# A change to a kernel

A Trainium2 kernel in raw Bass. Each change is traced through the code before it is run; then its result is given, and at the end why.

## The inputs

From the reference program:

~~~python
kernel_name = 'mk_perceiver_d1_seqx_r4_5a2f39'
~~~

The reference program's inputs, by name, type and shape:

~~~text
x: float32 [2, 256, 512]
ctx_2048: float32 [2, 4096, 512]
itok_BxS_0_1023: int32 [2, 256]
L0_xattn_W_kvc: float32 [512, 128]
L0_xattn_W_dq: float32 [512, 192]
L0_xattn_W_uq: float32 [192, 2048]
L0_xattn_W_qr: float32 [192, 1024]
L0_xattn_W_uk: float32 [128, 2048]
L0_xattn_W_kr: float32 [128, 64]
L0_xattn_W_uv: float32 [128, 2048]
L0_xattn_W_o: float32 [2048, 512]
L0_attn_Wq: float32 [512, 1024]
L0_attn_Wk: float32 [512, 512]
L0_attn_Wv: float32 [512, 512]
L0_attn_Wo: float32 [1024, 512]
L0_ffn_w_gate: float32 [1408, 512]
L0_ffn_w_up: float32 [1408, 512]
L0_ffn_w_down: float32 [512, 1408]
L0_ffn_up_reorder_index: int32 [512]
L0_ffn_down_reorder_index: int32 [1408]
~~~

## The kernel

This version passes the check below. Parts that the changes do not touch are left out, as marked.

~~~python
from contextlib import ExitStack
import numpy as np
import concourse.bass as bass
from concourse import mybir
F32 = mybir.dt.float32
BF16 = mybir.dt.bfloat16
I32 = mybir.dt.int32
U32 = mybir.dt.uint32
ALU = mybir.AluOpType
ACT = mybir.ActivationFunctionType
AX = mybir.AxisListType
P = 128
B, S, D = 2, 256, 512
LK = 4096
NT = B * S // P
TPB = S // P
DC = D // P
H, HD, KVC, QC, R = 16, 128, 128, 192, 64
QLO, QHI = P, QC - P
LOOKBACK = 8
WIN = LOOKBACK + 1
GQ = P // H
NG = P // GQ
GK = WIN * GQ
# ... lines 25 to 31 stand in the diff
ASCALE = 256.0 ** -0.5
VW = 66
FI = 1408
NB = FI // P
FCH = [(0, 3), (3, 3), (6, 3), (9, 2)]
NCH = len(FCH)
FW = 3 * P
NPC = NB + D // P
# ... lines 40 to 44 left out
NP = H // 2
NHG = H // HG
# ... lines 47 to 51 left out
        self.t, self.free, self.done, self.read = t, free, done, read
class Banks:
    def __init__(self, tensors, done, read):
        self.tensors, self.done, self.read = tensors, done, read
# ... lines 56 to 67 left out
class Own:
    def __init__(self, sem):
        self.sem, self.n = sem, 0
    def inc(self, ins):
        self.n += 1
        ins.then_inc(self.sem, 1)
# ... lines 74 to 79 left out
def qsteps(ti, place):
    first = sum(map(sum, QSTEPS[:ti])) + sum(QSTEPS[ti][:place])
    return range(first, first + QSTEPS[ti][place])
def qtops(ti, place):
    return [(j + 2) // 3 for j in qsteps(ti, place) if (j == 0 or j % 3 == 1) and (j + 2) // 3 < NPC]
def turned(ti, point):
    def out(t, place):
        return [j // 3 - 1 for j in qsteps(t, place) if j and j % 3 == 0]
# ... lines 88 to 91 left out
    return [p for place in {1: (0, 1), 2: (2, 3), 3: (4, 5), 4: (6, 7, 8)}[point] for p in out(ti, place)]
# ... lines 93 to 96 left out
class Arena:
    def __init__(self, nc, at):
        self.nc, self.at = nc, at
    def put(self, name, shape, dt=F32):
        size = int(np.prod(shape[1:])) * (2 if dt == BF16 else 4)
        t = self.nc.alloc_sbuf_tensor_at(name, shape, dt, offset=self.at)
        self.at += (size + 31) // 32 * 32
        return t
def build(nc, a, out):
    with ExitStack() as es:
        T, A, V, G, SP = nc.tensor, nc.scalar, nc.vector, nc.gpsimd, nc.sync
        def sem(name):
            return es.enter_context(nc.semaphore(name))
        banks = Banks([es.enter_context(nc.psum_tensor(f"ps{i}", [P, 512], F32)) for i in range(7)],
                      [sem(f"s_ps_done{i}") for i in range(7)], [sem(f"s_ps_read{i}") for i in range(7)])
        obank = Banks([es.enter_context(nc.psum_tensor("psO", [P, 512], F32))], [sem("s_po_done")], [sem("s_po_read")])
        at, ot_at = banks.slots, obank.slots
        m = Arena(nc, (nc.sbuf_base + 31) // 32 * 32)
        ident, identb = m.put("ident", [P, P]), m.put("identb", [P, P], BF16)
# ... lines 116 to 123 stand in the diff
        tri = m.put("tri", [P, P])
        at_rows = m.at
        cg, wkj = m.put("cg", [P, WIN * D]), m.put("wkj", [P, WIN * 2 * R])
        at_quant = m.at
        at_wr0 = m.at
        wr = [m.put("wr0", [P, FI])]
        wr.append(m.put("wr1", [P, FI]))
        at_wr2 = m.at
        wr.append(m.put("wr2", [P, FI]))
        at_wm = m.at
        wm = [m.put(f"wm{i}", [P, FI], BF16) for i in range(2)]
        at_fold = m.at
        gq, uq_hi = m.put("gq", [P, NP * PW]), m.put("uq_hi", [P, NP * P])
        at_vo = m.at
        vo = m.put("vo", [P, H * D])
# ... lines 139 to 146 stand in the diff
        kn = m.put("kn", [P, NG * KVC])
        at_pt = m.at
        pt = [m.put(f"pt{i}", [P, 4 * P]) for i in range(2)]
        at_pr = m.at
        pr = [m.put(f"pr{i}", [P, 4 * GK]) for i in range(4)]
        sm = [m.put(f"sm{i}", [P, 12]) for i in range(4)]
        at_oc = m.at
        oc = m.put("oc", [P, P * H])
        at_scores = m.at
        qc = m.put("qc", [P, 2 * P])
        ct = [m.put(f"ct{i}", [P, DC * 3 * P]) for i in range(2)]
        kc = m.put("kc", [P, NG * GK + GN - GK])
        at_kr = m.at
        kr = m.put("kr", [P, NG * GK + GN - GK])
        m.at = at_kr + 4 * HG * D
# ... lines 162 to 168 stand in the diff
        m = Arena(nc, at_qa)
        wo = [m.put(f"wo{g}", [HD, HG * D]) for g in range(2)]
        wo += [Arena(nc, at_kr).put("wo2", [HD, HG * D]), Arena(nc, at_wr0).put("wo3", [HD, HG * D])]
        m = Arena(nc, at_wr2)
        tw = [m.put(f"tw{i}", [P, PW + 2 * P]) for i in range(2)]
        kt9 = Arena(nc, at_pr).put("kt9", [P, WIN * 2 * R])
        m = Arena(nc, at_wm)
        uvT = [m.put(f"uvT{i}", [P, HG * HD]) for i in range(2)]
        m = Arena(nc, at_rows)
        wk, wv = m.put("wk", [P, DC * NKV * AD]), m.put("wv", [P, DC * NKV * AD])
# ... lines 179 to 182 left out
        wq = m.put("wq", [P, DC * NH * AD])
        assert m.at <= at_vo
        m = Arena(nc, at_vo)
        wao = m.put("wao", [P, 8 * D])
# ... lines 187 to 202 left out
        sn, kn2 = m.put("sn", [P, NH * AD]), m.put("kn2", [P, NKV * P])
        qT, kT = [m.put(f"qT{i}", [P, NKV * P]) for i in range(2)], [m.put(f"kT{i}", [P, NKV * P]) for i in range(3)]
        v1 = [m.put(f"v{i}", [P, NKV * VW]) for i in range(NT)]
        g, t = [m.put(f"g{i}", [P, FW]) for i in range(2)] + [g2, g3], m.put("t", [P, FI])
        ty = m.put("ty", [P, THALF[0][1] * P])
        rden = [m.put(f"rden{i}", [P, 2 * REP]) for i in range(2)]
        assert m.at <= nc.sbuf_usable_end
        qrows = nc.dram_tensor("q_rows", (NB, P, 2 * D), BF16).ap()
# ... lines 211 to 217 stand in the diff
        put_wb, put_sc = [sem(f"s_put_wb{i}") for i in range(3)], sem("s_put_sc")
        stored = sem("s_stored")
        s_var, s_rstd, s_hN = sem("s_var"), sem("s_rstd"), sem("s_hN")
        s_var_s, s_rstd_s, s_hN_s = sem("s_var_s"), sem("s_rstd_s"), sem("s_hN_s")
        s_var_f, s_rstd_f, s_xscale = sem("s_var_f"), sem("s_rstd_f"), sem("s_xscale")
        s_idx, s_eg, s_zero, s_msk = sem("s_idx"), sem("s_eg"), sem("s_zero"), sem("s_msk")
        s_wqs, s_wkj, s_exp, s_rec, s_prob = (sem(n) for n in ("s_wqs", "s_wkj", "s_exp", "s_rec", "s_prob"))
        s_identb, s_v1, s_srot, s_sn = sem("s_identb"), sem("s_v1"), sem("s_srot"), sem("s_sn")
        s_px, s_tri = sem("s_px"), sem("s_tri")
        s_wtop, s_wmag, s_wadd, s_wout, s_wsc = (sem(n) for n in ("s_wtop", "s_wmag", "s_wadd", "s_wout", "s_wsc"))
# ... lines 228 to 236 left out
        def by_hq(buf, h0, n, step=1):
            return buf[:].rearrange("p (q h) -> p h q", h=H)[:, h0:h0 + (n - 1) * step + 1:step, :]
# ... lines 239 to 246 left out
        def matmuls(parts):
            for o, terms in parts:
                for n, (l, rh) in enumerate(terms):
                    ins = T.matmul(o, l, rh, start=n == 0, stop=n == len(terms) - 1)
            return ins
        def pe_query_transposes(j):
            g = 2 * j // HG
            ps = take(("uq", j))
            for i, k in enumerate(("uq_lo", "uq_lo", "uq_hi")):
# ... lines 256 to 258 left out
                ins = T.transpose(ps.t[:, i * P:(i + 1) * P], src, ident[:])
# ... lines 260 to 263 left out
            for i in range(2):
                ins = T.transpose(ps.t[:, i * P:(i + 1) * P], uk[:, (2 * j + i) * HD:(2 * j + i + 1) * HD], ident[:])
# ... lines 266 to 277 left out
        def pe_value_transposes(g):
            ps = take(("uv", g))
            T.wait_ge(ld_w[g]["uv"], 16)
            for i in range(HG):
                h = g * HG + i
                ins = T.transpose(ps.t[:, i * P:(i + 1) * P], uv[:, h * HD:(h + 1) * HD], ident[:])
# ... lines 284 to 291 left out
        def pe_h_transpose(key, made, no):
            ps = take(key)
            T.wait_ge(made, no + 1)
            for k in range(DC):
                ins = T.transpose(ps.t[:, k * P:(k + 1) * P], hN[:, k * P:(k + 1) * P], ident[:])
            ins.then_inc(ps.done[0], 1)
        def pe_window_transposes(ti, s):
            for jj in range(3):
                ps = take(("wt", ti, 3 * s + jj))
                for k in range(DC):
                    o = (3 * s + jj) * D + k * P
                    ins = T.transpose(ps.t[:, k * P:(k + 1) * P], cg[:, o:o + P], ident[:])
                ins.then_inc(ps.done[0], 1)
        def pe_key_latents(ti, s):
# ... lines 306 to 309 left out
            matmuls([(ps.t[:, 0:3 * P], [(wkvc[:, k * KVC:(k + 1) * KVC], cb[:, k * 3 * P:(k + 1) * 3 * P])
                                         for k in range(DC)])]).then_inc(ps.done[0], 1)
        def pe_output_projection(ti, turn):
            po = take(("xo", ti), obank)
            if ti == 0:
                T.wait_ge(*at["vo", H - 2].read)
                T.wait_ge(*at["vo", H - 1].read)
            for n in range(4):
                T.wait_ge(*at["oc", ti, n].read)
            ov = oc[:].rearrange("p (q h) -> p h q", h=H)
            for h in range(H):
                if turn and h == H // 2:
                    pe_turn(turned(ti + 1, 4))
                ins = T.matmul(po.t[:], ov[:, h, :], vo[:, h * D:(h + 1) * D], start=h == 0, stop=h == H - 1)
# ... lines 324 to 326 left out
        def pe_turn(pieces):
            for p in pieces:
                T.wait_ge(s_wout, p + 1)
                T.wait_ge(s_identb, 1)
                for n, (o, blocks) in enumerate(halves(p)):
                    ps = take(("wq", p, n))
# ... lines 333 to 336 left out
        def pe_cross(ti):
            T.wait_ge(ld["cg"], 16 * (ti + 1))
            pe_window_transposes(ti, 0)
            for s in range(3):
# ... lines 341 to 344 left out
                if ti == 0 and s == 0:
                    T.wait_ge(ld["wkvc"], 16)
# ... lines 347 to 353 left out
            if ti == 0:
                T.wait_ge(ld["qtab"], 16 * NT)
                ps = take("qtabT")
                for k in range(NT):
                    ins = T.transpose(ps.t[:, k * P:(k + 1) * P], qtab[:, k * P:(k + 1) * P], ident[:])
# ... lines 359 to 361 left out
            if ti == 0:
                T.wait_ge(ld["wdq"], 32)
            matmuls([(pq.t[:, n * P:(n + 1) * P], [(wdq[:, (2 * k + n) * P:(2 * k + n + 1) * P], hT[:, k * P:(k + 1) * P])
# ... lines 365 to 368 left out
            for s in range(3):
                ps = take(("kr", ti, s))
                T.wait_ge(*at["kl", ti, s].read)
                kv = kc[:, 0:NG * GK].rearrange("p (g j q) -> p j g q", g=NG, j=WIN)
# ... lines 373 to 378 left out
            for m in range(2):
                for key, lo, hi in (("qr", wq_lo, wq_hi), ("qa", gq_lo, gq_hi)):
# ... lines 381 to 391 left out
            for n in range(4):
                ps = take(("kn", ti, n))
                for i in range(4):
                    g = 4 * n + i
                    ins = T.transpose(ps.t[0:GK, i * P:(i + 1) * P], kc[:, g * GK:(g + 1) * GK], ident[:])
                ins.then_inc(ps.done[0], 1)
            pe_turn(turned(ti, 3))
            for n in range(4):
                T.wait_ge(*at["qa", ti, n].read)
# ... lines 401 to 417 stand in the diff
                pe_output_projection(ti - 1, True)
            else:
                pe_turn(turned(0, 4) + turned(0, 5))
            for n in range(4):
                T.wait_ge(*at["kn", ti, n].read)
            pe_weights_transposed(ti, 0)
            for n in range(4):
                if n < 3:
# ... lines 426 to 431 left out
        def pe_weights_transposed(ti, n):
            ps = take(("pT", ti, n))
            T.wait_ge(s_prob, 4 * ti + n + 1)
            for i in range(4):
                ins = T.transpose(ps.t[0:GK, i * P:(i + 1) * P], pr[n][:, i * GK:(i + 1) * GK], ident[:])
            ins.then_inc(ps.done[0], 1)
        def pe_project_queries(i, n):
            ps = take(("sq", i, n))
            if i == 0 and n == 0:
                T.wait_ge(ld["wq"], 16)
            matmuls([(ps.t[:], [(hT[:, k * P:(k + 1) * P], wq[:, k * 1024 + n * 512:k * 1024 + (n + 1) * 512])
                                for k in range(DC)])]).then_inc(ps.done[0], 1)
        def pe_project_keys(i):
            ps = take(("sk", i))
            T.wait_ge(*at["shT", i].read)
            if i == 0:
                T.wait_ge(ld["wk"], 16)
            matmuls([(ps.t[:], [(hT[:, k * P:(k + 1) * P], wk[:, k * 512:(k + 1) * 512]) for k in range(DC)])]).then_inc(ps.done[0], 1)
        def pe_project_values(i):
            ps = take(("sv", i))
            if i == 0:
                T.wait_ge(ld["wv"], 16)
            matmuls([(ps.t[:], [(hT[:, k * P:(k + 1) * P], wv[:, k * 512:(k + 1) * 512]) for k in range(DC)])]).then_inc(ps.done[0], 1)
        def pe_project_transposes(i):
            for n in range(2):
                ps = take(("skT", i, n))
                T.wait_ge(s_sn, 3 * i + 1)
                for j in range(4):
                    ins = T.transpose(ps.t[:, j * P:(j + 1) * P], kn2[:, (4 * n + j) * P:(4 * n + j + 1) * P], ident[:])
                ins.then_inc(ps.done[0], 1)
            for n in range(2):
                ps = take(("sqT", i, n))
                T.wait_ge(s_sn, 3 * i + n + 2)
                for j in range(4):
                    ins = T.transpose(ps.t[:, j * P:(j + 1) * P], sn[:, (4 * n + j) * P:(4 * n + j + 1) * P], ident[:])
# ... lines 467 to 471 left out
        def pe_scores(i, u):
# ... lines 473 to 478 left out
            for n, (kh, kt) in enumerate(unit_blocks(i, u)):
                for r in range(REP):
                    h = slice(r * AD, (r + 1) * AD)
# ... lines 482 to 485 left out
        def pe_values(i, u):
# ... lines 487 to 493 left out
            for pair in range(khs[0] // 2, khs[-1] // 2 + 1):
                y = take(("y", i, pair))
                matmuls([(y.t[:, (2 * j + r) * VW:(2 * j + r + 1) * VW],
                          [(x[:, r * 512 + n * P:r * 512 + (n + 1) * P], v1[kt][:, kh * VW:(kh + 1) * VW])
                           for n, (kh, kt) in enumerate(blocks) if kh == 2 * pair + j])
                         for j in range(2) for r in range(REP)]).then_inc(y.done[0], 1)
        def pe_attention_transposes(i):
            for n in range(2):
                ps = take(("yT", i, n))
                T.wait_ge(*at["y", i, 3].read)
                for j in range(4):
                    ins = T.transpose(ps.t[:, j * P:(j + 1) * P], yn[:, (4 * n + j) * P:(4 * n + j + 1) * P], ident[:])
                ins.then_inc(ps.done[0], 1)
        def pe_attention_out(i):
            ps = take(("so", i))
            if i == 0:
                T.wait_ge(ld["wao"], 16)
            for n in range(2):
                T.wait_ge(*at["yT", i, n].read)
            matmuls([(ps.t[:], [(yT[:, k * P:(k + 1) * P], wao[:, k * D:(k + 1) * D]) for k in range(8)])]).then_inc(ps.done[0], 1)
# ... lines 514 to 531 left out
        def pe_t_transposes(i):
            for n, (o, blocks) in enumerate(THALF):
# ... lines 534 to 547 left out
        def tensor_program():
            T.wait_ge(ld["ident"], 16)
# ... lines 550 to 556 left out
            for ti in range(NT):
# ... lines 558 to 563 left out
            pe_turn(turned(NT, 0))
            pe_output_projection(NT - 1, False)
# ... lines 566 to 635 left out
        def act_swap():
            hf = R // 2
            A.wait_ge(ld["wqr"], 48)
# ... lines 639 to 654 left out
        def act_cross(ti):
# ... lines 656 to 678 left out
            if ti == 0:
                A.wait_ge(s_zero, 2)
            for s in range(3):
                ps = at["kr", ti, s]
                copy_out(kr[:, 0:NG * GK].rearrange("p (g j q) -> p j g q", g=NG, j=WIN)[:, 3 * s:3 * s + 3], ps,
                         ps.t[:, 0:3 * P].rearrange("p (j g q) -> p j g q", j=3, g=NG))
            act_turned(turned(ti, 1))
            act_quant(qtops(ti, 2) + qtops(ti, 3))
            for n in range(4):
                ps = at["qa", ti, n]
                copy_out(by_hq(qa, 8 * (n // 2) + n % 2, 4, 2), ps, ps.t[:].rearrange("p (h q) -> p h q", h=4))
# ... lines 690 to 692 left out
            for n in (0, 2):
                ps = at["kn", ti, n]
                copy_out(kn[0:GK, n * 512:(n + 1) * 512], ps, ps.t[0:GK, :])
# ... lines 696 to 702 left out
            if ti == NT - 1:
                A.wait_ge(*at["qc", NT - 1].done)
# ... lines 705 to 709 left out
            for n in range(4):
# ... lines 711 to 713 left out
                copy_out(pt[n % 2][0:GK, :], ps, ps.t[0:GK, :])
            act_quant([p for p in qtops(ti, 9) + qtops(ti, 10) if p in late])
        def act_quant(pieces):
            for p in pieces:
# ... lines 718 to 720 left out
                for k in range(segs):
                    act.inc(A.activation(w[:, k * n:(k + 1) * n], w[:, k * n:(k + 1) * n], ACT.Copy, scale=s[:, 4 + k:5 + k]))
# ... lines 723 to 726 left out
        def act_turned(pieces):
            for p in pieces:
                last = at["wq", p, len(halves(p)) - 1]
                A.wait_ge(*last.done)
                for n, (o, blocks) in enumerate(halves(p)):
                    ps = at["wq", p, n]
# ... lines 733 to 744 left out
        def act_unit(i, u):
            no = unit_no(i, u)
            x = px[no % 3]
            if no == 0:
                A.wait_ge(*ot_at["xo", NT - 1].done)
            if no >= 3:
                v, w = [(j, n) for j in range(NT) for n in range(units(j))][no - 3]
# ... lines 752 to 777 left out
        def act_t_magnitude(i):
            A.wait_ge(s_ttop, i + 1)
            if i:
                A.wait_ge(s_tq, 2 * i)
            for o, blocks in THALF:
                e = slice(o * P, (o + blocks) * P)
                A.activation(tm[:, e], t[:, e], ACT.Abs, scale=ts[i % 2][:, 4:5]).then_inc(s_tmag, 1)
        def act_t_transposed(i):
            if i:
                A.wait_ge(*ot_at["pd", i - 1].done)
# ... lines 788 to 796 stand in the diff
            for ti in range(NT):
                act_cross(ti)
            A.wait_ge(*at["kn", NT - 1, 3].done)
            act_project_values(0)
            act_turned(turned(NT, 0))
            act_h_transposed(1)
            act_project_transposes(0)
            act_unit(0, 0)
# ... lines 805 to 850 left out
        def dve_layer_norm(xin, st, hN, var, rstd, made, no):
            dve.inc(V.bn_stats(st[:, 0:6], xin))
            V.wait_ge(dve.sem, dve.n)
            dve.inc(V.bn_aggr(st[:, 6:8], st[:, 0:6]))
            V.wait_ge(dve.sem, dve.n)
            V.tensor_scalar(st[:, 8:9], st[:, 7:8], EPS, None, ALU.add).then_inc(var, 1)
            V.wait_ge(rstd, no + 1)
            V.tensor_scalar(hN[:], xin, st[:, 6:7], st[:, 9:10], ALU.subtract, ALU.mult).then_inc(made, 1)
        def dve_rope(ps, heads, cs, sn_, ra_, rb_, signal):
# ... lines 860 to 864 left out
            V.tensor_tensor(av, xv, cs.unsqueeze(1).to_broadcast([P, heads, AD]), ALU.mult).then_inc(signal, 1)
            V.tensor_tensor(bv[:, :, 0:hf], xv[:, :, hf:2 * hf], sn_[:, 0:hf].unsqueeze(1).to_broadcast([P, heads, hf]),
                            ALU.mult).then_inc(signal, 1)
            V.tensor_tensor(bv[:, :, hf:2 * hf], xv[:, :, 0:hf], sn_[:, hf:2 * hf].unsqueeze(1).to_broadcast([P, heads, hf]),
                            ALU.mult).then_inc(ps.read[0], 1)
        def dve_output_projection(ti):
            xin, po = x1[:, ti * D:(ti + 1) * D], ot_at["xo", ti]
            V.wait_ge(*po.done)
            V.tensor_tensor(xin, po.t[:], xin, ALU.add).then_inc(po.read[0], 1)
        def dve_indices():
            V.wait_ge(ld["segi"], 16)
            V.wait_ge(ld["bstart"], 16)
            dve.inc(V.tensor_copy(seg[:], segi[:]))
            V.wait_ge(dve.sem, dve.n)
            dve.inc(V.tensor_scalar(beg[:], seg[:], -float(LOOKBACK), 0.0, ALU.add, ALU.max))
            V.wait_ge(dve.sem, dve.n)
            dve.inc(V.tensor_scalar(beg[:], beg[:], float(LK - WIN), None, ALU.min))
            V.wait_ge(dve.sem, dve.n)
# ... lines 883 to 893 stand in the diff
            V.wait_ge(ld["wkr"], 48)
            V.wait_ge(ld["kt9"], 16)
            for c in range(2):
                dve.inc(V.tensor_tensor(wv4[:, :, c, :], tv[:, :, c, :], wkr[:, c * R:(c + 1) * R].unsqueeze(1).to_broadcast([P, WIN, R]),
                                        ALU.mult))
            V.wait_ge(dve.sem, dve.n)
            dve.inc(V.tensor_tensor(wv4[:, :, 0, :], wv4[:, :, 0, :], wv4[:, :, 1, :], ALU.add))
            V.wait_ge(dve.sem, dve.n)
# ... lines 902 to 905 left out
        def dve_cross(ti):
            for s in range(4):
                if s == 1:
                    xin = x1[:, ti * D:(ti + 1) * D]
                    if ti:
                        V.wait_ge(*at["hT", ti - 1].done)
                    else:
                        V.wait_ge(ld["x1"], 16)
# ... lines 914 to 922 left out
                                    ps.t[:].rearrange("p (k q) -> p k q", k=DC))
                if s:
                    ps = at["kl", ti, s - 1]
                    if ti:
                        V.wait_ge(*at["kn", ti - 1, 3].done)
                    copy_in(kc[:, 0:NG * GK].rearrange("p (g j q) -> p j g q", g=NG, j=WIN)[:, 3 * s - 3:3 * s], ps,
                            ps.t[:, 0:3 * P].rearrange("p (j g q) -> p j g q", j=3, g=NG))
                dve_quant(ti, s)
# ... lines 931 to 951 stand in the diff
            for n in range(4):
                ps = at["qr", ti, n]
                V.wait_ge(*ps.done)
                V.tensor_tensor(by_hq(qr, 8 * (n // 2) + n % 2, 4, 2), ps.t[:].rearrange("p (h q) -> p h q", h=4),
                                qtabT[:, ti * P:(ti + 1) * P].unsqueeze(1).to_broadcast([P, 4, P]), ALU.mult).then_inc(ps.read[0], 1)
                if n % 2:
                    dve_quant(ti, 4 + n // 2)
            for n in (1, 3):
                ps = at["kn", ti, n]
                copy_in(kn[0:GK, n * 512:(n + 1) * 512], ps, ps.t[0:GK, :])
            if ti == NT - 1:
                dve_self_norm(0)
            for n in range(4):
                p, s, ps = pr[n], sm[n], at["sc", ti, n]
                sv = ps.t[:, 0:4 * GN].rearrange("p (g k) -> p g k", g=4)[:, :, 0:GK]
# ... lines 967 to 970 left out
                dve.inc(V.tensor_reduce(s[:, 0:4], sv, AX.X, ALU.max))
                V.wait_ge(dve.sem, dve.n)
                V.tensor_tensor(pv, sv, s[:, 0:4].unsqueeze(2).to_broadcast([P, 4, GK]), ALU.subtract).then_inc(ps.read[0], 1)
                dve_quant(ti, 6 + n)
                V.wait_ge(s_exp, 4 * ti + n + 1)
                dve.inc(V.tensor_reduce(s[:, 4:8], pv, AX.X, ALU.add))
# ... lines 977 to 986 left out
        def dve_piece_top(p):
# ... lines 988 to 996 left out
            dve.inc(V.tensor_reduce(s[:, 0:segs], sv, AX.X, ALU.max, apply_absolute_value=True))
            V.wait_ge(dve.sem, dve.n)
            dve.inc(V.reciprocal(s[:, 2:2 + segs], s[:, 0:segs]))
            V.tensor_scalar(wsc[:, o:o + segs], s[:, 0:segs], -1.0 / FP8_MAX, None, ALU.mult).then_inc(s_wsc, 1)
            V.wait_ge(dve.sem, dve.n)
            V.tensor_scalar(s[:, 4:4 + segs], s[:, 2:2 + segs], FP8_MAX, None, ALU.mult).then_inc(s_wtop, 1)
        def dve_piece_round(p):
# ... lines 1004 to 1006 left out
            V.scalar_tensor_tensor(w, x, 1.5 * 2.0 ** 14, w, ALU.max, ALU.add).then_inc(s_wadd, 1)
        def dve_piece_out(p):
# ... lines 1009 to 1011 left out
            V.scalar_tensor_tensor(x, x, 1.5 * 2.0 ** 14, w, ALU.max, ALU.subtract).then_inc(s_wout, 1)
        def dve_quant(ti, place):
            for j in qsteps(ti, place):
# ... lines 1015 to 1022 left out
        def dve_self_norm(i):
            if i:
                V.wait_ge(*at["shT", i - 1].done)
            else:
                V.wait_ge(*at["hT", NT - 1].done)
            dve_layer_norm(x1[:, i * D:(i + 1) * D], st_s, hN, s_var_s, s_rstd_s, s_hN_s, i)
        def dve_self_rope(i, n):
            cos, sin = tab[:, i * P:i * P + AD], tab[:, i * P + AD:i * P + 2 * AD]
# ... lines 1031 to 1039 left out
        def dve_values(i, pair):
# ... lines 1041 to 1045 left out
            dve.inc(V.reciprocal(rd[:], y.t[:, AD:AD + (2 * REP - 1) * VW + 1:VW]))
            V.wait_ge(dve.sem, dve.n)
            V.tensor_tensor(yn[:, pair * 256:(pair + 1) * 256].rearrange("p (h d) -> p h d", d=AD), yv[:, :, 0:AD],
                            rd[:].unsqueeze(2).to_broadcast([P, 2 * REP, AD]), ALU.mult).then_inc(y.read[0], 1)
# ... lines 1050 to 1053 left out
        def dve_attention_add(i):
            ps, xo = at["so", i], x1[:, i * D:(i + 1) * D]
            V.wait_ge(*ps.done)
            V.tensor_tensor(xo, ps.t[:], xo, ALU.add).then_inc(ps.read[0], 1)
        def dve_x_norm(i):
            w, xin = xs[i % 2], x1[:, i * D:(i + 1) * D]
# ... lines 1060 to 1062 left out
            dve.inc(V.bn_stats(st_f[:, 0:6], xin))
            V.wait_ge(dve.sem, dve.n)
            dve.inc(V.bn_aggr(st_f[:, 6:8], st_f[:, 0:6]))
# ... lines 1066 to 1068 left out
            V.tensor_scalar(st_f[:, 8:9], st_f[:, 7:8], EPS, None, ALU.add).then_inc(s_var_f, 1)
            dve.inc(V.tensor_scalar(xf[:], xin, st_f[:, 6:7], None, ALU.subtract))
# ... lines 1071 to 1073 left out
            dve.inc(V.tensor_reduce(w[:, 0:1], xf[:], AX.X, ALU.max, apply_absolute_value=True))
            V.wait_ge(dve.sem, dve.n)
            dve.inc(V.reciprocal(w[:, 1:2], w[:, 0:1]))
            V.wait_ge(dve.sem, dve.n)
            V.tensor_scalar(w[:, 4:5], w[:, 1:2], FP8_MAX * 2.0 ** 20, None, ALU.mult).then_inc(s_xtop, 1)
            dve.inc(V.tensor_scalar(w[:, 2:3], w[:, 1:2], FP8_MAX, None, ALU.mult))
            V.wait_ge(dve.sem, dve.n)
            dve.inc(V.tensor_scalar(xy[:], xf[:], w[:, 2:3], None, ALU.mult))
            V.wait_ge(s_rstd_f, i + 1)
            V.tensor_scalar(w[:, 3:4], w[:, 0:1], st_f[:, 9:10], -1.0 / FP8_MAX, ALU.mult, ALU.mult).then_inc(s_xscale, 1)
        def dve_x_round(i):
            V.wait_ge(s_xmag, i + 1)
            V.wait_ge(s_xscale, i + 1)
            dve.inc(V.scalar_tensor_tensor(xy[:], xm[:], ROUND, xy[:], ALU.max, ALU.add))
# ... lines 1088 to 1090 left out
            V.scalar_tensor_tensor(xq[:], xm[:], ROUND, xy[:], ALU.max, ALU.subtract).then_inc(s_xq, 1)
        def dve_up(i):
# ... lines 1093 to 1098 left out
            for c in range(NCH):
# ... lines 1100 to 1104 left out
                V.scalar_tensor_tensor(g[c][:, 0:n], ps.t[:, 0:n], xs[i % 2][:, 3:4], wsg[:, o:o + n],
                                       ALU.mult, ALU.mult).then_inc(ps.read[0], 1)
                ps = at["pu", i, c]
                V.wait_ge(*ps.done)
                V.scalar_tensor_tensor(t[:, o:o + n], ps.t[:, 0:n], xs[i % 2][:, 3:4], wsu[:, o:o + n],
                                       ALU.mult, ALU.mult).then_inc(ps.read[0], 1)
        def dve_gates(i):
            for c in range(NCH):
# ... lines 1113 to 1115 left out
                V.tensor_tensor(t[:, o:o + n], t[:, o:o + n], g[c][:, 0:n], ALU.mult).then_inc(s_gated, 1)
                V.wait_ge(s_gated, NCH * i + c + 1)
                dve.inc(V.tensor_reduce(tops[:, c:c + 1], t[:, o:o + n], AX.X, ALU.max, apply_absolute_value=True))
        def dve_t_top(i):
# ... lines 1120 to 1124 left out
            dve.inc(V.tensor_reduce(w[:, 0:1], tops[:], AX.X, ALU.max))
            V.wait_ge(dve.sem, dve.n)
            dve.inc(V.reciprocal(w[:, 3:4], w[:, 0:1]))
            V.wait_ge(dve.sem, dve.n)
            V.tensor_scalar(w[:, 4:5], w[:, 3:4], FP8_MAX * 2.0 ** 20, None, ALU.mult).then_inc(s_ttop, 1)
            dve.inc(V.tensor_scalar(w[:, 1:2], w[:, 3:4], FP8_MAX, None, ALU.mult))
            dve.inc(V.tensor_scalar(w[:, 2:3], w[:, 0:1], -1.0 / FP8_MAX, None, ALU.mult))
        def dve_t_round(i):
# ... lines 1133 to 1135 left out
            for n, (o, blocks) in enumerate(THALF):
                e, y = slice(o * P, (o + blocks) * P), ty[:, 0:blocks * P]
# ... lines 1138 to 1140 left out
                dve.inc(V.tensor_scalar(y, t[:, e], w[:, 1:2], None, ALU.mult))
                V.wait_ge(s_tmag, 2 * i + n + 1)
                V.wait_ge(dve.sem, dve.n)
                dve.inc(V.scalar_tensor_tensor(y, tm[:, e], ROUND, y, ALU.max, ALU.add))
                V.wait_ge(dve.sem, dve.n)
                V.scalar_tensor_tensor(tq[:, e], tm[:, e], ROUND, y, ALU.max, ALU.subtract).then_inc(s_tq, 1)
        def dve_finish(i):
            po, xin = ot_at["pd", i], x1[:, i * D:(i + 1) * D]
# ... lines 1149 to 1152 left out
            V.wait_ge(*po.done)
            V.scalar_tensor_tensor(ot[:], po.t[:], ts[i % 2][:, 2:3], wsd[:], ALU.mult, ALU.mult).then_inc(po.read[0], 1)
            V.wait_ge(*po.read)
            V.tensor_tensor(ot[:], ot[:], xin, ALU.add).then_inc(s_ot, 1)
        def vector_program():
            dve_indices()
            V.wait_ge(ld["ident"], 16)
            V.tensor_copy(identb[:], ident[:]).then_inc(s_identb, 1)
# ... lines 1161 to 1166 stand in the diff
            dve_self_rope(0, 0)
            dve_self_rope(0, 1)
            dve_self_rope(0, 2)
            dve_self_norm(1)
            dve_output_projection(NT - 1)
            dve_project_transposes(0)
            dve_self_rope(1, 0)
            dve_self_rope(1, 1)
# ... lines 1175 to 1238 left out
        def pool_rstd(st, var, rstd, no):
            G.wait_ge(var, no + 1)
            G.tensor_tensor(st[:, 9:10], st[:, 8:9], half[:], ALU.pow).then_inc(rstd, 1)
        def pool_gather(ti):
            if ti == 0:
                G.wait_ge(s_idx, 2)
            else:
                G.wait_ge(*at["wt", ti - 1, 8].done)
            G.indirect_dma_start(cg[:], None, a["ctx"].rearrange("b s d -> (b s) d"),
                                 bass.IndirectOffsetOnAxis(ap=idxc[:, ti:ti + 1], axis=0)).then_inc(ld["cg"], 16)
        def pool_cross(ti):
            pool_rstd(st, s_var, s_rstd, ti)
            if ti == 0:
                G.wait_ge(*at["vo", H - 1].done)
                G.memset(kr[:, NG * GK:], 0.0).then_inc(s_zero, 1)
                for p in range(3):
                    pool_rows(p)
            if ti + 1 < NT:
                pool_gather(ti + 1)
            for place in range(4):
                pool_quant(ti, place)
            pool_quant(ti, 4)
            pool_quant(ti, 5)
            if ti == NT - 1:
                pool_rstd(st_s, s_var_s, s_rstd_s, 0)
            for n in range(4):
                pv = pr[n][:].rearrange("p (g k) -> p g k", g=4)
                G.wait_ge(s_rec, 4 * ti + n + 1)
                G.tensor_tensor(pv, pv, sm[n][:, 8:12].unsqueeze(2).to_broadcast([P, 4, GK]), ALU.mult).then_inc(s_prob, 1)
            for place in range(6, 11):
                pool_quant(ti, place)
        def pool_rows(p):
            if p >= 3:
                G.wait_ge(s_wout, p - 2)
            else:
                G.wait_ge(ld["di"], 16)
            G.indirect_dma_start(wr[p % 3][:, 0:2 * D], None, a["w_gu"],
                                 bass.IndirectOffsetOnAxis(ap=di[:, p:p + 1], axis=0)).then_inc(ld_wr[p % 3], 16)
        def pool_quant(ti, place):
            for j in qsteps(ti, place):
                if j and j % 3 == 0 and j // 3 + 2 < NB:
                    pool_rows(j // 3 + 2)
        def pool_self_rope(i, n):
# ... lines 1282 to 1285 left out
            G.wait_ge(s_srot, 2 * j + 2)
            G.wait_ge(*ps.read)
            if n == 0:
                if i:
                    G.wait_ge(*at["skT", i - 1, 1].done)
                G.tensor_tensor(kn2[:].rearrange("p (h c d) -> p h c d", h=8, c=2), av.unsqueeze(2).to_broadcast([P, 8, 2, AD]),
                                bv.unsqueeze(2).to_broadcast([P, 8, 2, AD]), ALU.add).then_inc(s_sn, 1)
            else:
                if i:
                    G.wait_ge(*at["sqT", i - 1, n - 1].done)
                G.tensor_tensor(sn[:, (n - 1) * 512:n * 512], sa[j % 2][:], sbb[j % 2][:], ALU.add).then_inc(s_sn, 1)
        def pool_mask(i, u):
            no = unit_no(i, u)
            G.wait_ge(s_px, no + 1)
            if no == 0:
                G.wait_ge(ld["tri"], 16)
            if i % TPB:
                x = px[no % 3][:].rearrange("p (h k q) -> p h k q", k=2, q=P)[:, :, 1, :]
                G.tensor_tensor(x, x, tri[:].unsqueeze(1).to_broadcast([P, 4, P]), ALU.mult).then_inc(s_tri, 1)
            else:
                x = px[no % 3][:].rearrange("p (h q) -> p h q", q=P)
# ... lines 1307 to 1317 stand in the diff
            for t in pt:
                G.memset(t[:], 0.0)
            G.wait_ge(s_zero, 1)
            for ti in range(NT):
                pool_cross(ti)
            G.wait_ge(*at["kn", NT - 1, 3].done)
            for v in v1:
                ins = G.memset(v[:].rearrange("p (x w) -> p x w", w=VW)[:, :, AD:], 1.0)
# ... lines 1326 to 1361 left out
        def sp_piece(p):
# ... lines 1363 to 1365 left out
            for n in range(len(halves(p))):
                SP.wait_ge(*at["wq", p, n].read)
# ... lines 1368 to 1371 left out
        def sp_heads(g):
            c = slice(g * HG * HD, (g + 1) * HG * HD)
            SP.dma_start(uv[:, c], a["W_uv"][:, c]).then_inc(ld_w[g]["uv"], 16)
            SP.dma_start(wo[g][:].rearrange("p (h d) -> p h d", h=HG), a["W_o"][c, :].rearrange("(h p) d -> p h d", p=HD)).then_inc(ld_w[g]["wo"], 16)
        def sync_program():
            SP.dma_start(ident[:], a["eye"]).then_inc(ld["ident"], 16)
            SP.dma_start(segi[:], a["itok"].rearrange("b (t p) -> p (b t)", p=P)).then_inc(ld["segi"], 16)
            SP.dma_start(bstart[:], a["bstart"]).then_inc(ld["bstart"], 16)
            SP.dma_start(qrow[:], a["qrow"]).then_inc(ld["qrow"], 16)
            for g in range(NHG):
                c = slice(g * HG * HD, (g + 1) * HG * HD)
                SP.dma_start(uq_lo[:, c], a["W_uq"][0:QLO, c]).then_inc(ld_w[g]["uq_lo"], 16)
                hi = a["W_uq"][QLO:QC, c].rearrange("r (j i n) -> r i j n", i=2, n=HD)
                for i in range(2):
                    SP.dma_start(uq_hi[i * QHI:(i + 1) * QHI, g * HG * HD // 2:(g + 1) * HG * HD // 2].rearrange("r (j n) -> r j n", n=HD),
                                 hi[:, i]).then_inc(ld_w[g]["uq_hi"], 16)
            sp_heads(0)
            SP.dma_start(wkvc[:].rearrange("p (k n) -> p k n", k=DC), a["W_kvc"].rearrange("(k p) n -> p k n", p=P)).then_inc(ld["wkvc"], 16)
# ... lines 1390 to 1396 stand in the diff
            SP.dma_start(wd[:, :, QC:], a["W_dq"][:, QLO:QC].rearrange("(k p) n -> p k n", p=P)).then_inc(ld["wdq"], 16)
            SP.wait_ge(*at["g", NP - 1].done)
            SP.dma_start(kt9[:], a["ktab"].rearrange("j d -> (j d)").unsqueeze(0).to_broadcast([P, WIN * 2 * R])).then_inc(ld["kt9"], 16)
            SP.dma_start(wkr[:, 0:R], a["W_kr"]).then_inc(ld["wkr"], 16)
            SP.dma_start(wkr[:, R:R + R // 2], a["W_kr"][:, R // 2:R]).then_inc(ld["wkr"], 16)
            SP.dma_start(wkr[:, R + R // 2:2 * R], a["W_kr"][:, 0:R // 2]).then_inc(ld["wkr"], 16)
            sp_heads(3)
            SP.dma_start(wqr_lo[:].rearrange("p (h c d) -> p h c d", c=2, d=R)[:, :, 0, :],
                         a["W_qr"][0:QLO, :].rearrange("r (h d) -> r h d", d=R)).then_inc(ld["wqr"], 16)
            hi = a["W_qr"][QLO:QC, :].rearrange("r (j i d) -> r i j d", i=2, d=R)
            for i in range(2):
                SP.dma_start(wqr_hi[i * QHI:(i + 1) * QHI, :].rearrange("p (j c d) -> p j c d", c=2, d=R)[:, :, 0, :],
                             hi[:, i]).then_inc(ld["wqr"], 16)
            SP.dma_start(tab[:].rearrange("p (t d) -> p t d", t=NT), a["qtab"].rearrange("(t p) d -> p t d", p=P)).then_inc(ld["tab"], 16)
            SP.dma_start(tri[:], a["tri"]).then_inc(ld["tri"], 16)
            for p in range(11):
                sp_piece(p)
            SP.wait_ge(*at["wt", NT - 1, 8].done)
            SP.dma_start(wk[:].rearrange("p (k n) -> p k n", k=DC), a["Wk"].rearrange("(k p) n -> p k n", p=P)).then_inc(ld["wk"], 16)
            SP.dma_start(wv[:].rearrange("p (k n) -> p k n", k=DC), a["Wv"].rearrange("(k p) n -> p k n", p=P)).then_inc(ld["wv"], 16)
            sp_piece(11)
            SP.wait_ge(*at["qa", NT - 1, 3].done)
            SP.dma_start(wq[:].rearrange("p (k n) -> p k n", k=DC), a["Wq"].rearrange("(k p) n -> p k n", p=P)).then_inc(ld["wq"], 16)
# ... lines 1420 to 1426 left out
            SP.wait_ge(*at["sc", NT - 1, 3].done)
            for j, (w, name) in enumerate(((qwg, "qwg"), (qwu, "qwu"))):
                SP.dma_start(w[:].rearrange("p (c f) -> p c f", c=NB), qrows[:, :, j * D:(j + 1) * D].rearrange("c p f -> p c f")).then_inc(ld[name], 16)
            SP.dma_start(qwd[:].rearrange("p (c f) -> p c f", c=DC), qdown.rearrange("c p f -> p c f")).then_inc(ld["qwd"], 16)
            SP.wait_ge(*ot_at["xo", NT - 1].done)
            SP.dma_start(wao[:].rearrange("p (k n) -> p k n", k=8), a["Wo"].rearrange("(k p) n -> p k n", p=P)).then_inc(ld["wao"], 16)
            SP.wait_ge(put_sc, 16)
            sv = scales[0:2 * NB, :].rearrange("(c g) p -> g c p", g=2)
            SP.dma_start(wsg[:].rearrange("p (c q) -> p c q", c=NB), sv[0:1].to_broadcast([P, NB, P])).then_inc(ld["wsg"], 16)
            SP.dma_start(wsu[:].rearrange("p (c q) -> p c q", c=NB), sv[1:2].to_broadcast([P, NB, P])).then_inc(ld["wsu"], 16)
            SP.dma_start(wsd[:], scales[2 * NB:, :].rearrange("c p -> (c p)").unsqueeze(0).to_broadcast([P, D])).then_inc(ld["wsd"], 16)
            for i in range(NT):
                SP.wait_ge(s_ot, i + 1)
                SP.dma_start(out.rearrange("b s d -> (b s) d")[i * P:(i + 1) * P, :], ot[:]).then_inc(stored, 16)
            SP.wait_ge(stored, 16 * NT)
# ... lines 1442 to 1447 left out
def constants():
    f = np.float32
    half = R // 2
    inv = (1.0 / 10000.0 ** (np.arange(half, dtype=np.float64) / half)).astype(f)
    ang = (np.arange(S, dtype=f)[:, None] * inv).astype(f)
    cos, sin = np.cos(ang), np.sin(ang)
    tab = np.concatenate([cos, cos, -sin, sin], axis=1).astype(f)
    far = np.arange(-LK, S, dtype=np.float64)[:, None] * inv.astype(np.float64)
    cos, sin = np.cos(far), np.sin(far)
    q = np.arange(P)
    own = np.where((np.arange(GK)[None, :] % GQ) == (q[:, None] % GQ), 0.0, NEG)
    place = np.broadcast_to(np.arange(GK) // GQ, (P, GK))
    tiles = np.arange(NT)
    return {
        "eye": np.eye(P, dtype=f),
        "tri": np.triu(np.ones((P, P), f)),
        "ktab": tab[:WIN],
# ... lines 1465 to 1471 stand in the diff
    "x": "x", "ctx": "ctx_2048", "itok": "itok_BxS_0_1023",
    "W_kvc": "L0_xattn_W_kvc", "W_dq": "L0_xattn_W_dq", "W_uq": "L0_xattn_W_uq", "W_qr": "L0_xattn_W_qr",
    "W_uk": "L0_xattn_W_uk", "W_kr": "L0_xattn_W_kr", "W_uv": "L0_xattn_W_uv", "W_o": "L0_xattn_W_o",
    "Wq": "L0_attn_Wq", "Wk": "L0_attn_Wk", "Wv": "L0_attn_Wv", "Wo": "L0_attn_Wo",
    "w_down": "L0_ffn_w_down",
    "d_idx": "L0_ffn_down_reorder_index",
}
def kernel(**inputs):
    import concourse.bacc as bacc
    from concourse.bass_utils import run_bass_kernel_spmd as run
    arrays = {"in_" + k: np.ascontiguousarray(inputs[v]) for k, v in NAMES.items()}
    arrays["in_w_gu"] = np.concatenate([inputs["L0_ffn_w_gate"], inputs["L0_ffn_w_up"]], axis=1)
    arrays.update({"in_" + k: v for k, v in constants().items()})
    nc = bacc.Bacc("TRN2", target_bir_lowering=False, num_devices=1)
    a = {k[3:]: nc.dram_tensor(k, v.shape, mybir.dt.from_np(v.dtype), kind="ExternalInput").ap()
# ... lines 1487 to 1491 left out
~~~

## The check

Each version is built for the chip and then run in the instruction-level simulator with its race detector on. The run must end, and the outputs must be finite and agree with the reference within bounds. A version can fail by a data race, a semaphore race, a deadlock, NaN or inf, wrong values, a read of memory that it has not written, or a refusal by the build. The simulator fills memory that was never written with NaN and refuses most reads of bytes that still belong to an earlier tile.

## Change 1, to the kernel above

~~~diff
--- before.py
+++ after.py
@@ -25,7 +25,6 @@
 GN = 96
 XSCALE = 1.0 / float(np.sqrt(np.float32(HD + R)))
 NEG = -1e30
-MB = 4
 NH, NKV, AD = 16, 8, 64
 REP = NH // NKV
 SOFTCAP = 50.0
@@ -116,8 +115,8 @@
         x1, tab = m.put("x1", [P, NT * D]), m.put("tab", [P, NT * P])
         half, st, st_s = m.put("half", [P, 1]), m.put("st", [P, 12]), m.put("st_s", [P, 12])
         hN, hT = m.put("hN", [P, D]), m.put("hT", [P, D])
-        segi = m.put("segi", [P, NT], I32)
-        seg, beg, upos, bstart, qrow = (m.put(n, [P, NT]) for n in ("seg", "beg", "upos", "bstart", "qrow"))
+        segi, useg_i = m.put("segi", [P, NT], I32), m.put("useg_i", [NT * GQ, NG], I32)
+        seg, beg, bstart, qrow = (m.put(n, [P, NT]) for n in ("seg", "beg", "bstart", "qrow"))
         idxc, idxq, di = m.put("idxc", [P, NT], I32), m.put("idxq", [P, NT], I32), m.put("di", [P, NB], I32)
         wsc = m.put("wsc", [P, 2 * NB + D // P])
         wst = [m.put(f"wst{i}", [P, 6]) for i in range(3)]
@@ -139,8 +138,8 @@
         at_small = m.at
         wqr_hi, qtab = m.put("wqr_hi", [P, NP * 2 * R]), m.put("qtab", [P, NT * P])
         wdq, wkvc, wkr = m.put("wdq", [P, DC * 2 * P]), m.put("wkvc", [P, DC * KVC]), m.put("wkr", [P, 2 * R])
-        pat, mtmp = m.put("pat", [P, 2 * GK]), m.put("mtmp", [P, 2 * GK])
-        msk = m.put("msk", [P, MB * GN], BF16)
+        pat, mtmp = m.put("pat", [NT * GQ, 2 * GK]), m.put("mtmp", [NT * GQ, 4 * GK])
+        useg = m.put("useg", [NT * GQ, NG])
         wm.append(m.put("wm2", [P, FI], BF16))
         m.at = at_small + SMALL
         at_tiles = m.at
@@ -162,7 +161,7 @@
         at_qa = m.at
         qa, qr = (m.put(n, [P, P * H]) for n in ("qa", "qr"))
         wqr_lo, qtabT = m.put("wqr_lo", [P, H * 2 * R]), m.put("qtabT", [P, NT * P])
-        eg = m.put("eg", [P, NG // MB * P], BF16)
+        eg, msk = m.put("eg", [P, NT * P], BF16), m.put("msk", [P, NG * GN], BF16)
         assert m.at <= nc.sbuf_usable_end
         uq_lo = Arena(nc, at_tiles).put("uq_lo", [P, H * HD])
         uk, uv = Arena(nc, at_pt).put("uk", [KVC, H * HD]), Arena(nc, at_oc).put("uv", [KVC, H * HD])
@@ -211,7 +210,7 @@
         qdown = nc.dram_tensor("q_down", (DC, P, FI), BF16).ap()
         scales = nc.dram_tensor("q_scales", (2 * NB + D // P, P), F32).ap()
         ld = {n: sem("s_ld_" + n) for n in (
-            "ident", "segi", "bstart", "pat", "wdq", "x1", "tab", "wkvc", "wkr", "wqr", "wq", "wk", "wv", "wao", "tri", "cg", "kt9", "qrow", "qtab", "di",
+            "ident", "segi", "bstart", "pat", "useg", "wdq", "x1", "tab", "wkvc", "wkr", "wqr", "wq", "wk", "wv", "wao", "tri", "cg", "kt9", "qrow", "qtab", "di",
             "qwg", "qwu", "qwd", "wsg", "wsu", "wsd")}
         ld_w = [{n: sem(f"s_ld_{n}{g}") for n in ("uq_lo", "uq_hi", "uk", "uv", "wo")} for g in range(NHG)]
         ld_wr, ld_wd = [sem(f"s_ld_wr{i}") for i in range(3)], [sem(f"s_ld_wd{i}") for i in range(3)]
@@ -401,17 +400,19 @@
                 T.wait_ge(*at["qr", ti, n].read)
             for s in range(3):
                 T.wait_ge(*at["kr", ti, s].read)
-            T.wait_ge(s_msk, ti + 1)
             if ti == 0:
+                T.wait_ge(s_msk, 1)
                 T.wait_ge(s_eg, 1)
                 T.wait_ge(s_zero, 2)
             for n in range(4):
                 ps = take(("sc", ti, n))
-                matmuls([(ps.t[:, i * GN:(i + 1) * GN],
-                          [(eg[:, g % (NG // MB) * P:(g % (NG // MB) + 1) * P], msk[:, g // (NG // MB) * GN:(g // (NG // MB) + 1) * GN]),
-                           (qa[:, g * P:(g + 1) * P], kc[:, g * GK:g * GK + GN]),
-                           (qr[:, g * P:(g + 1) * P], kr[:, g * GK:g * GK + GN])])
-                         for i, g in enumerate(range(4 * n, 4 * n + 4))]).then_inc(ps.done[0], 1)
+                T.matmul(ps.t[:, 0:4 * GN], eg[:, ti * P:(ti + 1) * P], msk[:, 4 * n * GN:4 * (n + 1) * GN], start=True, stop=False)
+                for i in range(4):
+                    g = 4 * n + i
+                    T.matmul(ps.t[:, i * GN:(i + 1) * GN], qa[:, g * P:(g + 1) * P], kc[:, g * GK:g * GK + GN], start=False, stop=False)
+                    ins = T.matmul(ps.t[:, i * GN:(i + 1) * GN], qr[:, g * P:(g + 1) * P], kr[:, g * GK:g * GK + GN],
+                                   start=False, stop=i == 3)
+                ins.then_inc(ps.done[0], 1)
             if ti == NT - 1:
                 pe_h_transpose(("shT", 0), s_hN_s, 0)
             if ti:
@@ -788,9 +789,15 @@
             for n, (o, blocks) in enumerate(THALF):
                 ps = at["tq", i, n]
                 copy_out(tqT[:, o * P:(o + blocks) * P], ps, ps.t[:].bitcast(BF16)[:, 0:blocks * P])
+        def act_mask_loads():
+            A.dma_start(pat[:], a["pat"]).then_inc(ld["pat"], 16)
+            for ti in range(NT):
+                A.dma_start(useg_i[ti * GQ:(ti + 1) * GQ, :],
+                            a["itok"].rearrange("b s -> (b s)")[ti * P:(ti + 1) * P].rearrange("(g q) -> q g", q=GQ)).then_inc(ld["useg"], 16)
         def scalar_program():
             for g in range(NHG):
                 A.dma_start(uk[:, g * HG * HD:(g + 1) * HG * HD], a["W_uk"][:, g * HG * HD:(g + 1) * HG * HD]).then_inc(ld_w[g]["uk"], 16)
+            act_mask_loads()
             for j in range(NP):
                 act_query_fold(j)
             act_output_fold(0)
@@ -883,11 +890,36 @@
             V.tensor_tensor(idxc[:], beg[:], bstart[:], ALU.add).then_inc(s_idx, 1)
             V.wait_ge(ld["qrow"], 16)
             V.tensor_tensor(idxq[:], qrow[:], beg[:], ALU.subtract).then_inc(s_idx, 1)
-            dve.inc(V.tensor_tensor(upos[:], seg[:], beg[:], ALU.subtract))
             V.wait_ge(ld["ident"], 16)
-            dve.inc(V.tensor_reduce(mtmp[:, 0:P // MB], ident[:].rearrange("p (b q) -> p q b", b=MB), AX.X, ALU.add))
-            V.wait_ge(dve.sem, dve.n)
-            V.tensor_copy(eg[:].rearrange("p (q h) -> p q h", h=H), mtmp[:, 0:P // MB].unsqueeze(2).to_broadcast([P, P // MB, H])).then_inc(s_eg, 1)
+            V.wait_ge(s_zero, 1)
+            V.tensor_copy(eg[0:NT * GQ, :].rearrange("p (q h) -> p q h", h=H),
+                          ident[0:NT * GQ, 0:NT * GQ].unsqueeze(2).to_broadcast([NT * GQ, NT * GQ, H])).then_inc(s_eg, 1)
+        def dve_masks():
+            V.wait_ge(ld["pat"], 16)
+            V.wait_ge(ld["useg"], 16 * NT)
+            dve.inc(V.tensor_scalar(useg[:], useg_i[:], -float(LOOKBACK), 0.0, ALU.add, ALU.max))
+            V.wait_ge(dve.sem, dve.n)
+            dve.inc(V.tensor_scalar(useg[:], useg[:], float(LK - WIN), None, ALU.min))
+            V.wait_ge(dve.sem, dve.n)
+            dve.inc(V.tensor_tensor(useg[:], useg_i[:], useg[:], ALU.subtract))
+            V.wait_ge(dve.sem, dve.n)
+            shape = [NT * GQ, 4, GK]
+            for b in range(4):
+                tv = mtmp[:].rearrange("p (g k) -> p g k", k=GK)
+                dve.inc(V.tensor_tensor(tv, pat[:, GK:].unsqueeze(1).to_broadcast(shape),
+                                        useg[:, 4 * b:4 * (b + 1)].unsqueeze(2).to_broadcast(shape), ALU.subtract))
+                V.wait_ge(dve.sem, dve.n)
+                dve.inc(V.scalar_tensor_tensor(mtmp[:], mtmp[:], float(LOOKBACK), mtmp[:], ALU.add, ALU.mult))
+                V.wait_ge(dve.sem, dve.n)
+                dve.inc(V.tensor_scalar(mtmp[:], mtmp[:], 0.0, NEG, ALU.is_gt, ALU.mult))
+                V.wait_ge(dve.sem, dve.n)
+                ins = V.tensor_tensor(msk[0:NT * GQ, 4 * b * GN:4 * (b + 1) * GN].rearrange("p (g k) -> p g k", k=GN)[:, :, 0:GK], tv,
+                                      pat[:, 0:GK].unsqueeze(1).to_broadcast(shape), ALU.add)
+                if b < 3:
+                    dve.inc(ins)
+                else:
+                    ins.then_inc(s_msk, 1)
+                V.wait_ge(dve.sem, dve.n)
         def dve_key_rotations():
             wv4 = wkj[:].rearrange("p (j c d) -> p j c d", c=2, d=R)
             tv = kt9[:].rearrange("p (j c d) -> p j c d", c=2, d=R)
@@ -931,21 +963,8 @@
             if ti == 0:
                 for g in range(1, NHG):
                     dve_output_fold(g)
-                V.wait_ge(ld["pat"], 16)
             else:
                 V.wait_ge(*at["sc", ti - 1, 3].done)
-            uc = upos[:, ti:ti + 1]
-            V.tensor_scalar(mtmp[:, 0:GK], pat[:, GK:], uc, NEG, ALU.is_gt, ALU.mult)
-            dve.inc(V.tensor_scalar(mtmp[:, GK:], pat[:, GK:], uc, -float(LOOKBACK), ALU.subtract, ALU.is_lt))
-            V.wait_ge(dve.sem, dve.n)
-            dve.inc(V.scalar_tensor_tensor(mtmp[:, GK:], mtmp[:, GK:], NEG, mtmp[:, 0:GK], ALU.mult, ALU.add))
-            V.wait_ge(dve.sem, dve.n)
-            if ti == 0:
-                V.wait_ge(s_zero, 1)
-            for b in range(MB):
-                r = slice(b * P // MB, (b + 1) * P // MB)
-                ins = V.tensor_tensor(msk[r, b * GN:b * GN + GK], mtmp[r, GK:], pat[r, 0:GK], ALU.add)
-            ins.then_inc(s_msk, 1)
             if ti == 0:
                 dve_key_rotations()
                 V.wait_ge(*at["qtabT"].read)
@@ -1161,6 +1180,7 @@
             for j in range(NP):
                 ps = at["g", j]
                 copy_in(gq[:, j * PW:(j + 1) * PW], ps, ps.t[:, 0:PW])
+            dve_masks()
             dve_output_fold(0)
             for ti in range(NT):
                 dve_cross(ti)
@@ -1307,11 +1327,12 @@
                 G.tensor_tensor(x, x, tri[:].unsqueeze(1).to_broadcast([P, 8, P]), ALU.mult).then_inc(s_tri, 1)
         def gpsimd_program():
             G.memset(half[:], -0.5)
+            G.memset(msk[:], 0.0)
+            G.memset(eg[:], 0.0).then_inc(s_zero, 1)
             pool_gather(0)
             for ti in range(NT):
                 G.indirect_dma_start(qtab[:, ti * P:(ti + 1) * P], None, a["rtab"],
                                      bass.IndirectOffsetOnAxis(ap=idxq[:, ti:ti + 1], axis=0)).then_inc(ld["qtab"], 16)
-            G.memset(msk[:], 0.0).then_inc(s_zero, 1)
             G.memset(kc[:, NG * GK:], 0.0)
             G.wait_ge(*at["g", NP - 1].done)
             G.memset(kn[:], 0.0)
@@ -1390,7 +1411,6 @@
             SP.dma_start(x1[:].rearrange("p (t d) -> p t d", t=NT), a["x"].rearrange("b (t p) d -> p (b t) d", p=P)).then_inc(ld["x1"], 16)
             sp_heads(1)
             SP.dma_start(di[:], a["d_idx"].rearrange("(c p) -> p c", p=P)).then_inc(ld["di"], 16)
-            SP.dma_start(pat[:], a["pat"]).then_inc(ld["pat"], 16)
             sp_heads(2)
             wd = wdq[:].rearrange("p (k n) -> p k n", k=DC)
             SP.dma_start(wd[:, :, 0:QC], a["W_dq"].rearrange("(k p) n -> p k n", p=P)).then_inc(ld["wdq"], 16)
@@ -1465,7 +1485,7 @@
         "qtab": np.concatenate([tab] * B, axis=0),
         "rtab": np.concatenate([cos, cos, -sin, sin], axis=1).astype(f),
         "qrow": (LK + tiles[None, :] % TPB * P + q[:, None]).astype(f),
-        "pat": np.concatenate([own, place], axis=1).astype(f),
+        "pat": np.concatenate([own, place], axis=1)[:NT * GQ].astype(f),
         "bstart": np.broadcast_to((tiles // TPB * LK).astype(f), (P, NT)).copy(),
     }
 NAMES = {
~~~

### Trace

1. Hunks in order.
- `MB` goes.
- `useg_i` [32, 16] I32 enters the head arena (NT*GQ = 32, NG = 16); `upos` goes.
- `pat` is [32, 144], `mtmp` [32, 288], `useg` [32, 16]; `msk` leaves the small area.
- `eg` is [128, 512] and `msk` [128, 1536], both BF16, at the end of the `at_qa` arena.
- Semaphore "useg" is added.
- PE scores: one mask matmul per bank, then eight with `start=False`; the `s_msk` wait is only at ti == 0.
- `act_mask_loads` issues one `pat` DMA and four `useg_i` DMAs.
- DVE: `eg` is built from `ident[0:32, 0:32]`; `dve_masks` is new; the per-tile mask code goes.
- Pool: memsets of `msk` and `eg` move to the front, and `s_zero` rises on the second.
- The SP load of `pat` goes; the `pat` constant is cut to 32 rows.

2. Indexing of mask and selector. Does partition r of `msk` meet the right query? The DMA for ti gives `useg_i[8ti+q, g] = itok[128ti + 8g + q]`. `eg` is written through "p (q h)", so partition r is one in columns 16r to 16r+15. For ti = 0, q = 0 these are 0..15; for ti = 2, q = 3, r = 19 and columns 304..319, inside 256..383; for ti = 3, q = 7, r = 31 and columns 496..511. `qa[:, g*P:(g+1)*P]` is stored as (q h), so column 16q+h of group g is query 8g+q. They agree. `pat` row r tests k % 8 against r % 8 = q, so cutting to 32 rows keeps the pattern.

3. Mask arithmetic. The old code put NEG where place > u or place - u < -8. The new code takes d = place - u, then (d + 8) * d, then `is_gt` 0 times NEG. The product is positive exactly for d > 0 or d < -8, and zero at d = 0 and d = -8. `useg` follows the same three operations as `seg` and `beg`: seg - min(max(seg - 8, 0), 4087). For token 3 u = 3; for token 500 u = 8. The largest magnitude, 2e30, fits BF16, and zero rows of `eg` times finite `msk` give zero. No difference in value.

4. PSUM flags. Each `sc` bank first gets `T.matmul(ps.t[:, 0:4 * GN], eg[...], msk[...], start=True, stop=False)`, 384 columns, under the 512 limit. For n = 0 the slice is 0:384, for n = 3 it is 1152:1536, the end of `msk`. The Trainium skill's PSUM page states that a first matmul clears bits over the whole bank and sets them on the columns written. The eight later matmuls write columns inside 0..383 and so add. None has `start=True`, so no partial sum is dropped. `ins.then_inc(ps.done[0], 1)` sits on the last matmul, and matmuls complete in program order.

5. First writes. The PE reads all 128 partitions of `eg` and `msk`, while DVE writes only 0..31. `G.memset(msk[:], 0.0)` and `G.memset(eg[:], 0.0)` fill the rest, and columns 72..95 of each group too. The signal is on the second memset. Is the first covered? The GPSIMD page says core k handles its own partitions of each instruction in sequence, and the second instruction completes when all eight cores are done, so each core has passed its share of the first. DVE waits `V.wait_ge(s_zero, 1)` before the `eg` copy, and `dve_masks` follows on the same queue. The second `s_zero` increment remains the later `kr` memset by Pool itself, so threshold 1 has only one source that can reach it first.

6. Start-up cycle? Pool issues its memsets without waits, then `pool_gather(0)` waits `s_idx` 2. DVE increments `s_idx` twice before its new `s_zero` wait. ACT issues its mask loads without waits after the `uk` loads. `dve_masks` then needs 16 on "pat" and 64 on "useg"; four DMAs of 16 meet it exactly, and only the full total is waited for. No cycle appears.

7. DVE hazards in `dve_masks`. Each of the three `useg` steps is followed by `V.wait_ge(dve.sem, dve.n)`. In trip b = 0, subtract, square-like product, compare and `msk` write are each waited; trip b = 1 rewrites `mtmp` only after the write of b = 0 was counted. In trip b = 3 the last write goes to `s_msk` and the trailing wait is already met. The PE waits `s_msk` 1 and `s_eg` 1 at ti == 0, and nothing rewrites these buffers for tiles 1 to 3, so dropping the per-tile wait is safe. Broadcast operands are three-dimensional, all SBUF inputs start at partition 0, and `useg_i` is converted on read by the engine. The ACT DMA slices partitions 0, 8, 16, 24, which is a DMA and not a compute operand.

8. Removed waits. The old block held the waits on `pat` and `s_zero`; both now stand in `dve_masks` and `dve_indices`. `V.wait_ge(*at["sc", ti - 1, 3].done)` stays as context and still guards `qr`.

9. Space. The small area loses 576 + 576 + 768 and gains 576 + 1152 + 64: 128 bytes less. The head grows by 32 (64 for `useg_i`, less 32 for `upos`). The `at_qa` arena grows by 3072. SMALL is left out, so the total cannot be formed; the assert decides.

10. Overlays of the new `msk` place. From `at_qa`: `qa` 8192, `qr` 8192, `wqr_lo` 8192, `qtabT` 2048, `eg` 1024, so `msk` covers 27648 to 30720. Early tenants `wo[0]` and `wo[1]`, if HG is 4, take 8192 each and end at 16384. Late tenants are the question: `v1` is filled by Pool after `at["kn", NT - 1, 3].done`, before the last `sc` matmuls read `msk`. If `v1` reached those bytes, that would be a race. The arena base for `sn` to `rden` is in lines left out. The existing wait on "kn" suggests `v1` lies over something already dead by then, such as `wqr_lo` or `ct`, rather than beyond `eg`; that is not proved. Some other late writes visible wait longer, such as `qwg` on the last "sc" and px on the last "xo".

11. Weighing. Indices, values, flags, first writes and waits all close on printed lines. The riskiest new access is the PE read of `msk` in its new place; its writes are closed by `T.wait_ge(s_msk, 1)`, while late reuse rests on unprinted layout. After that come the space assert and the mixed I32 and F32 operands. The forecast is a pass, with a race on an overlay as the main alternative.

Verdict before the run: it passes the check (chance of passing: 80 in 100).

### Result

The version passed the check. It also gave the right result on a Trainium2 chip.

## Why change 1 passed

A near version failed with a data race:

~~~text
RaceCondition: Single-core race (core 0)
WRITE(kn_92) without proper synchronization with prior op WRITE(wm2_91) which is Activation instruction #86, but this WRITE is only synchronized with Activation instructions through #85.
Prior Instruction I-2905 : ACT Activation wait:S[s_act_own]>=6 out=[dt.bfloat16@wm2_91_set:[[1408, 128], [1, 1024]]] in=[dt.float32@wr2_76_set:[[1408, 128], [1, 1024]], 0, 1048576, 0] func=ActivationFunctionType.Abs  update:S[s_wmag]++1
Current Instruction I-2915 : ACT Activation wait:S[s_ps_done0]>=17 out=[dt.float32@kn_92_set:[[2048, 72], [1, 512]]] in=[dt.float32@ps0_set:[[512, 72], [1, 512]], 0, 1, 0] func=ActivationFunctionType.Copy  update:S[s_ps_read0]++1
~~~

From that version to this one:

~~~diff
--- before.py
+++ after.py
@@ -140,5 +140,5 @@
         wdq, wkvc, wkr = m.put("wdq", [P, DC * 2 * P]), m.put("wkvc", [P, DC * KVC]), m.put("wkr", [P, 2 * R])
         pat, mtmp = m.put("pat", [NT * GQ, 2 * GK]), m.put("mtmp", [NT * GQ, 4 * GK])
-        msk, useg = m.put("msk", [P, NG * GN], BF16), m.put("useg", [NT * GQ, NG])
+        useg = m.put("useg", [NT * GQ, NG])
         wm.append(m.put("wm2", [P, FI], BF16))
         m.at = at_small + SMALL
@@ -162,5 +162,5 @@
         qa, qr = (m.put(n, [P, P * H]) for n in ("qa", "qr"))
         wqr_lo, qtabT = m.put("wqr_lo", [P, H * 2 * R]), m.put("qtabT", [P, NT * P])
-        eg = m.put("eg", [P, NT * P], BF16)
+        eg, msk = m.put("eg", [P, NT * P], BF16), m.put("msk", [P, NG * GN], BF16)
         assert m.at <= nc.sbuf_usable_end
         uq_lo = Arena(nc, at_tiles).put("uq_lo", [P, H * HD])
~~~

The place that could break is the small area. `m.at = at_small + SMALL` sets the pointer back to a fixed place, and `kn` is put there. No printed assert checks that the buffers before it, `wm2` last, end below it. The code decides this rule.

In the near version `msk`, 16 × 96 × 2 = 3072 bytes, stood there. `pat` 576, `mtmp` 1152, `msk` and `useg` 64 make 4864 bytes, against 576 + 576 + 768 = 1920 in the passing kernel. Counted from `at_small`, `wm2` therefore began 2944 bytes later and ran into `kn`. The message names the pair: ACT instruction I-2905 writes 1024 BF16 elements (2048 bytes) of `wm2`, and I-2915 writes `kn` on 72 partitions, synchronized only through #85. No wait ties `kn` to `wm2`, because the plan gives them separate bytes. In the passing kernel the lower total kept them apart.

Here `eg, msk = m.put("eg", [P, NT * P], BF16), m.put("msk", [P, NG * GN], BF16)` moves `msk` out. The three remaining buffers take 1792 bytes, so `wm2`, counted from `at_small`, ends 128 bytes earlier than in the passing kernel. At the new place `assert m.at <= nc.sbuf_usable_end` bounds the 3072 bytes. The near version on a chip: not run.

The trace in hindsight. Step 9 decided it with "128 bytes less" (1920 out, 1792 in), but treated it as a space total and did not name `kn`, the neighbour of `wm2`. Step 9 is false in "the assert decides" for the small area: the reset to `at_small + SMALL` has no printed assert, and the near version was built and run. The assert does cover `at_qa`. Step 10 rested on left-out layout and a guess about `v1`; its offsets 27648 to 30720 are right. It is false in saying that `v1` is filled before the last `sc` matmuls read `msk`: Pool first runs `pool_cross(NT - 1)`, whose `G.wait_ge(s_rec, 4 * ti + n + 1)` for n = 3 waits for the softmax of the last `sc` bank, so those matmuls are done by then. Step 1 is false in that the memset of `eg` moves to the front: only the memset of `msk` moves, and that of `eg` is new. The pass shows no race there in the simulator, and settles the space and the mixed dtypes for the build. The correct result on the chip is a separate run.

To carry over. When buffers grow or move inside an area whose end is set by a constant with no assert, add up that area in bytes against the passing version and name the buffer that starts at its end.
